# A change to a kernel

A Trainium2 kernel in Tile. Each change is traced through the code before it is run; then its result is given, and at the end why.

## The inputs

From the reference program:

~~~python
kernel_name = 'mk_gnn_preln_d2_gnn_r8_118a41'
~~~

The reference program's inputs, by name, type and shape:

~~~text
x: float32 [12500, 128]
src: int32 [200000]
dst: int32 [200000]
edge_attr_50: float32 [200000, 50]
L0_gnn_W_rel: float32 [128, 128]
L0_gnn_W_root: float32 [128, 128]
L0_gnn_b_rel: float32 [128]
L1_gnn_We1: float32 [50, 128]
L1_gnn_be1: float32 [128]
L1_gnn_We2: float32 [128, 128]
L1_gnn_be2: float32 [128]
L1_gnn_Wn1: float32 [128, 128]
L1_gnn_bn1: float32 [128]
L1_gnn_Wn2: float32 [128, 128]
L1_gnn_bn2: float32 [128]
~~~

## The kernel

This version passes the check below.

~~~python
import math
from contextlib import ExitStack
import concourse.bass as bass
import concourse.tile as tile
from concourse import mybir
from concourse.bass import ds
from concourse.masks import make_identity
from concourse._compat import with_exitstack
F32 = mybir.dt.float32
I32 = mybir.dt.int32
U8 = mybir.dt.uint8
AF = mybir.ActivationFunctionType
ALU = mybir.AluOpType
AX = mybir.AxisListType
PSUM = bass.MemoryType.PSUM
DRAM = bass.MemoryType.DRAM
P = 128
D = 128
GT = 8
GE = GT * P
W = 80
WG = 512
GL = 4
NB = 4
HB = 6
LB = 3
OB = 3
EG = 2
XB = 4
FB = 4
EP = 51
HELP = ((3, 4), (3, 5))
HC = (60, 56)
HW = 4
TABLE = 16512
HL = 16
EPS = 1e-5
def batches_of(n_nodes):
    batches = []
    n0 = 0
    while n0 < n_nodes:
        nt = min(NB, (n_nodes - n0) // P)
        rows = P if nt else n_nodes - n0
        nt = max(nt, 1)
        batches.append((n0, rows, nt))
        n0 += rows * nt
    return batches
def last_groups(n_nodes, n_edges):
    ng = -(-n_edges // GE)
    groups = []
    for end in range(NB * P, n_nodes + NB * P, NB * P):
        share = min(end / n_nodes, 1.0)
        edges = share * n_edges + 5 * math.sqrt(n_edges * share * (1 - share)) + 16
        groups.append(min(ng - 1, -(-math.ceil(edges) // GE) - 1))
    return groups
def helped(n_nodes, n_edges):
    ng = n_edges // GE
    nbt = len(last_groups(n_nodes, n_edges))
    layers = []
    for begin, (tiles, groups) in ((min(ng, -(-nbt // 2) + FB) + 1, HELP[0]), (1, HELP[1])):
        ends = [begin - 1 - -(i + 1) * groups // tiles for i in range(ng * tiles // groups)]
        slots = [ends[:i].count(e) for i, e in enumerate(ends)]
        layers.append((begin, [(e + HW, s, e) for s, e in zip(slots, ends) if e + HW < ng - 1]))
    return layers
def help_places(n_nodes, n_edges):
    places, begins, begin = [], [], 0
    for _, groups in helped(n_nodes, n_edges):
        begins.append(begin)
        places += [(j % P, begin + j // P) for j in range(len(groups))]
        begin += -(-max(len(groups), 1) // P)
    return places, begins + [begin]
def starts_needed(n_nodes, n_edges):
    ng = -(-n_edges // GE)
    need = [0] * ng
    for b, e in enumerate(last_groups(n_nodes, n_edges)):
        for g in range(e + 1, ng):
            need[g] = min((b + 1) * NB * P, n_nodes)
    return need
@with_exitstack
def kernel_body(
    ctx: ExitStack,
    tc: tile.TileContext,
    n_edges: int,
    x: bass.AP,
    src_t: bass.AP,
    dst_t: bass.AP,
    ef_t: bass.AP,
    need: bass.AP,
    help_t: bass.AP,
    w_rel_t: bass.AP,
    w_root_t: bass.AP,
    b_rel: bass.AP,
    we1: bass.AP,
    be1: bass.AP,
    we2: bass.AP,
    be2: bass.AP,
    wn1: bass.AP,
    bn1: bass.AP,
    wn2: bass.AP,
    bn2: bass.AP,
    out: bass.AP,
):
    nc = tc.nc
    N = x.shape[0]
    EF = we1.shape[0]
    assert EF <= EP == ef_t.shape[0]
    NT = src_t.shape[1]
    NG = NT // GT
    NW = -(-N // WG)
    assert NG <= 512 and N + W <= NW * WG
    ready = last_groups(N, n_edges)
    NBT = len(ready)
    batches = [(b * NB * P, min(NB, -(-(N - b * NB * P) // P))) for b in range(NBT)]
    FG = min(NG, -(-NBT // 2) + FB)
    places, blocks = help_places(N, n_edges)
    helps = [
        (layer, h, slot, e, begin, j)
        for layer, (begin, groups) in enumerate(helped(N, n_edges))
        for j, (h, slot, e) in enumerate(groups)
    ]
    helped_groups = [(layer, h) for layer, h, *_ in helps]
    def rows_of(ap, n0, rows, nt):
        return ap[n0 : n0 + rows * nt, :].rearrange("(t p) d -> p t d", p=rows)
    def all_rows(t, rows, nt):
        return t.unsqueeze(1).to_broadcast([P, NB, D])[:rows, :nt, :]
    const = ctx.enter_context(tc.tile_pool(name="const", bufs=1))
    dram = ctx.enter_context(tc.tile_pool(name="dram", bufs=1, space=DRAM))
    def single(shape, name, dtype=F32):
        return const.tile(shape, dtype, name=name)
    h0_d = dram.tile([N, D], F32, name="h0_d")
    h1_d = dram.tile([N, D], F32, name="h1_d")
    keep_d = dram.tile([N, D], F32, name="keep_d")
    both = single([P, 2 * NW * WG], "both")
    halves = both[:, : NW * WG], both[:, NW * WG :]
    agg = halves[1]
    keep = halves[0].rearrange("p (t d) -> p t d", d=D)
    both_b = both.bitcast(U8)
    src_sb = single([P, NT], "src_sb", I32)
    rel = single([P, NG, GT], "rel")
    base_i = single([1, NG], "base_i", I32)
    bad_i = single([1, 1], "bad_i", I32)
    w_root_sb, w_rel_sb = single([D, D], "w_root_sb"), single([D, D], "w_rel_sb")
    we1_sb, we2_sb = single([EF, D], "we1_sb"), single([D, D], "we2_sb")
    wn1_sb, wn2_sb = single([D, D], "wn1_sb"), single([D, D], "wn2_sb")
    be1_sb, bn1_sb = single([D, 1], "be1_sb"), single([D, 1], "bn1_sb")
    be2_sb = single([P, D], "be2_sb")
    b_rel_r, bn2_r = single([1, NB, D], "b_rel_r"), single([1, NB, D], "bn2_r")
    ident, iota = single([P, P], "ident"), single([P, WG], "iota")
    eps, ones_c, ones_r = single([P, 1], "eps"), single([P, 1], "ones_c"), single([1, P], "ones_r")
    zero = single([P, 1], "zero")
    with (
        tc.tile_pool(name="fast", bufs=1) as fp,
        tc.tile_pool(name="fast_ps", bufs=1, space=PSUM) as pp,
    ):
        def many(n, shape, name, dtype=F32):
            return [fp.tile(shape, dtype, name=f"{name}{i}") for i in range(n)]
        base_f, need_f, count = (many(1, [1, NG], n)[0] for n in ("base_f", "need_f", "count"))
        inside_n, = many(1, [P, 1], "inside_n")
        total, = many(1, [1, 2], "total")
        hs = many(HB, [P, GT, D], "hs")
        oh = many(OB, [P, GT, W], "oh")
        ef = many(2, [P, EG * GE], "ef")
        dst_i = ef[1][:, :NT].bitcast(I32).rearrange("p (g t) -> p g t", t=GT)
        hid = many(2, [P, GT * P], "hid")
        assert blocks[-1] <= GT
        help_i = hid[1][:, : blocks[-1] * P].bitcast(I32).rearrange("p (b i) -> p b i", i=P)
        st, mv = many(2, [P, NB, 6], "st"), many(2, [P, NB, 2], "mv")
        sd, rs, nm = many(2, [P, NB], "sd"), many(2, [P, NB], "rs"), many(2, [P, NB], "nm")
        stn, mvn = many(3, [P, NB, 6], "stn"), many(3, [P, NB, 2], "mvn")
        sdn, rsn, nmn = (many(3, [P, NB], n) for n in ("sdn", "rsn", "nmn"))
        xt = many(XB, [P, NB, D], "xt")
        hc = many(3, [P, P], "hc")
        hc_b = [t.bitcast(U8) for t in hc]
        help_at, = many(1, list(help_t.shape), "help_at", I32)
        h0 = many(3, [P, NB, D], "h0")
        h1 = h0[:2]
        hid2 = many(1, [P, NB * P], "hid2")
        assert NT <= EG * GE
        io_b, ap0, ap1, b3 = (pp.tile([P, WG], F32, name=f"bank{i}") for i in range(4))
        hp_b, wp_b = (pp.tile([P, 2 * WG], F32, name=f"pair{i}") for i in range(2))
        io, ap = io_b[:, :W], [ap0[:, :W], ap1[:, :W]]
        op = b3.rearrange("p (t d) -> p t d", d=D)
        wp = wp_b.rearrange("p (t d) -> p t d", d=D)
        tp = [wp_b[:, c : c + WG].rearrange("p (t d) -> p t d", d=P) for c in (0, WG)]
        b4 = hp_b[:, :WG]
        zero_b = io.bitcast(U8)[:, :4]
        AB = len(ap)
        V, A, T, G, S = nc.vector, nc.scalar, nc.tensor, nc.gpsimd, nc.sync
        sems, counts, seen, done = {}, {}, {}, {}
        def inc(ins, sem, by=1):
            if sem not in sems:
                sems[sem], counts[sem] = tc.alloc_semaphore(f"s_{sem}"), 0
            ins.then_inc(sems[sem], by)
            counts[sem] += by
            return sem, counts[sem]
        def at(engine, *needs):
            best = {}
            for need_ in needs:
                if need_ is not None:
                    best[need_[0]] = max(best.get(need_[0], 0), need_[1])
            for sem, n in best.items():
                if n > seen.get((engine.engine, sem), 0):
                    seen[engine.engine, sem] = n
                    engine.wait_ge(sems[sem], n)
        tiles_of = [min(GT, -(-(n_edges - g * GE) // P)) for g in range(NG)]
        def fetch(layer, g):
            k = layer * NG + g
            at(G, done["src", 0 if g < 8 else 1], done.get(("ap", k - (HB if g < NG - 8 else LB))))
            if layer:
                at(G, *(done["h1 out", b] for b in range(max(0, NBT - 2), NBT)))
            elif g >= FG:
                at(G, *(done["h0 out", b] for b in range(max(0, NBT - 3), NBT)))
            for t in range(tiles_of[g] - helped_groups.count((layer, g))):
                ins = G.indirect_dma_start(
                    out=hs[k % HB][:, t, :], out_offset=None,
                    in_=h1_d if layer else x if g < FG else h0_d,
                    in_offset=bass.IndirectOffsetOnAxis(
                        ap=src_sb[:, g * GT + t : g * GT + t + 1], axis=0
                    ),
                )
                done["hs", k] = inc(ins, f"hs{k % HB}", 16)
        def compare(layer, g):
            n = tiles_of[g]
            k = layer * NG + g
            at(V, done.get(("ap", k - OB)), done["rel"])
            return V.tensor_tensor(
                oh[k % OB][:, :n, :],
                io.unsqueeze(1).to_broadcast([P, n, W]),
                rel[:, g, :n].unsqueeze(2).to_broadcast([P, n, W]),
                ALU.is_equal,
            )
        def moments(xr, n, rows, st_, mv_, free):
            at(V, *free)
            for t in range(n):
                ins = V.bn_stats(st_[:rows, t, :], xr[:rows, t, :])
            at(V, inc(ins, "dve"))
            for t in range(n):
                ins = V.bn_aggr(mv_[:rows, t, :], st_[:rows, t, :])
            return inc(ins, "dve")
        def deviations(n, rows, mv_, sd_, ready_):
            at(A, ready_)
            ins = A.activation(sd_[:rows, :n], mv_[:rows, :n, 1], AF.Sqrt, bias=eps[:rows])
            return inc(ins, "act")
        def stats(xr, n, rows, st_, mv_, sd_, free):
            return deviations(n, rows, mv_, sd_, moments(xr, n, rows, st_, mv_, free))
        def scales(n, rows, mv_, sd_, rs_, nm_, ready_):
            at(V, ready_)
            ins = V.reciprocal(rs_[:rows, :n], sd_[:rows, :n])
            at(V, inc(ins, "dve"))
            ins = V.scalar_tensor_tensor(
                nm_[:rows, :n], mv_[:rows, :n, 0], -1.0, rs_[:rows, :n], op0=ALU.mult, op1=ALU.mult
            )
            return inc(ins, "dve")
        def normalized(h, xr, n, rows, rs_, nm_):
            for t in range(n):
                ins = A.activation(
                    h[:rows, t, :], xr[:rows, t, :], AF.Relu,
                    bias=nm_[:rows, t : t + 1], scale=rs_[:rows, t : t + 1],
                )
            return inc(ins, "act")
        pending, later, clock = [], [], [0]
        def push(unit):
            clock[0] += 1
            unit[0]()
            while pending:
                pending.pop()()
            pending.append(unit[1])
            while later and later[0][0] <= clock[0]:
                later.pop(0)[1]()
        def norm(g, c):
            n = min(NB, tiles_of[g] - c * NB)
            xr = hs[g % HB][:, c * NB : (c + 1) * NB, :]
            dev = []
            def first():
                dev.append(stats(xr, n, P, st[c], mv[c], sd[c], (done["hs", g], done.get(("h", c)))))
            def second():
                at(A, scales(n, P, mv[c], sd[c], rs[c], nm[c], *dev))
                done["h", c] = done["h of", g] = normalized(xr, xr, n, P, rs[c], nm[c])
            return first, second
        def load(g):
            n = min(EG, NG - g)
            e = ef[g // EG % 2]
            at(S, done.get(("hp", g - EG - 1)), done["inside"])
            ins = S.dma_start(out=e[:EP, : n * GE], in_=ef_t[:, g * GE : (g + n) * GE])
            done["ef", g // EG] = inc(ins, f"ef{g // EG % 2}", 16)
        def hidden(g):
            n = tiles_of[g] * P
            at(T, done["ef", g // EG], done.get(("hid", g - 1)), done["const"])
            e = ef[g // EG % 2][:EF, g % EG * GE : (g % EG + 1) * GE]
            for c in range(0, n, WG):
                m = min(WG, n - c)
                ins = T.matmul(hp_b[:, c : c + m], we1_sb, e[:, c : c + m], start=True, stop=True)
            done["hp", g] = inc(ins, "pe")
            at(A, done["hp", g], done.get(("wp", g - 2)), done["help"])
            ins = A.activation(hid[g % 2][:, :n], hp_b[:, :n], AF.Silu, bias=be1_sb)
            done["hid", g] = inc(ins, "act")
        def weigh(g):
            n = tiles_of[g]
            at(T, done["hid", g], done.get(("msg", g - 1)), done["keep", NBT - 1])
            if not g:
                at(T, *(done.get(("hx", k)) for k in range(NG)))
            for t in range(n):
                ins = T.matmul(
                    wp[:, t, :], hid[g % 2][:, t * P : (t + 1) * P], we2_sb, start=True, stop=True
                )
            done["wp", g] = inc(ins, "pe")
            compare(1, g)
            hook()
            at(V, done["wp", g])
            w, h = wp[:, :n, :], hs[(NG + g) % HB][:, :n, :]
            ins = V.tensor_add(w, w, be2_sb.unsqueeze(1).to_broadcast([P, n, D]))
            added = inc(ins, "dve")
            hook()
            at(V, added, done["hs", NG + g], done.get(("hx", NG + g)))
            done["msg", g] = inc(V.tensor_mul(h, w, h), "dve")
            hook()
        def scatter(layer, g):
            k = layer * NG + g
            if layer:
                at(T, done["msg", g])
            else:
                at(T, done["h of", g] if g < FG else done["hs", k], done["oh", k], done.get(("hx", k)))
            at(T, done.get(("add", k - AB)))
            for t in range(tiles_of[g]):
                ins = T.matmul(
                    ap[k % AB], hs[k % HB][:, t, :], oh[k % OB][:, t, :],
                    start=(t == 0), stop=(t == tiles_of[g] - 1),
                )
            done["ap", k] = inc(ins, "pe")
        firsts = {}
        def add(layer, g):
            k = layer * NG + g
            if g % GL == 0:
                _, firsts[k] = nc.values_load_multi_w_load_instructions(
                    base_i[0:1, g : min(g + GL, NG)],
                    engines=[mybir.EngineType.DVE], min_val=0, max_val=N - 1,
                    skip_runtime_bounds_check_because="targets are nodes",
                )
            at(V, done["ap", k], done.get(("add", k - 1)), *done["sums", layer])
            window = halves[1 - layer][:, ds(firsts[k - g % GL][g % GL], W)]
            done["add", k] = inc(V.tensor_add(window, window, ap[k % AB]), "dve")
            return done["add", k]
        def node_dma(b, sb, dram_, sem, load, second=None):
            n0, nt = batches[b]
            whole = min(nt, (N - n0) // P)
            if whole:
                parts = [(S, sb[:, :whole, :], rows_of(dram_, n0, P, whole))]
            else:
                parts = []
            if whole < nt:
                left = N - n0 - whole * P
                parts.append((second or S, sb[:left, whole, :], dram_[n0 + whole * P : N, :]))
            for engine, chip, memory in parts:
                o, i = (chip, memory) if load else (memory, chip)
                last = inc(engine.dma_start(out=o, in_=i), sem, 16)
            return last
        def node_load(b, dram_=x):
            at(S, done.get(("xt free", b % XB)))
            done["xt", b] = node_dma(b, xt[b % XB], dram_, f"xt{b % XB}", True)
        def node_first(b):
            n0, nt = batches[b]
            xr, h, i = xt[b % XB], h0[b % 3], b % 2
            dev = []
            def first():
                dev.append(
                    stats(xr, nt, P, stn[i], mvn[i], sdn[i], (done["xt", b], done.get(("h0", b - 2))))
                )
            def second():
                at(A, scales(nt, P, mvn[i], sdn[i], rsn[i], nmn[i], *dev))
                at(A, done.get(("h0 out", b - 3)), done.get(("turned", b - 3)))
                done["h0", b] = done["xt free", b % XB] = normalized(h, xr, nt, P, rsn[i], nmn[i])
                at(S, done["h0", b])
                done["h0 out", b] = node_dma(b, h, h0_d, f"h0out{b % 3}", False)
                if b + XB < NBT:
                    node_load(b + XB)
                at(T, done["h0", b], done.get(("table", b - 2)), done["ident"])
                for t in range(nt):
                    ins = T.transpose(tp[i][:, t, :], h[:, t, :], ident)
                done["turned", b] = inc(ins, "pe")
                later.append((clock[0] + 2, lambda: node_table(b, tp[i])))
            return first, second
        def node_table(b, turned):
            n0, nt = batches[b]
            m = nt * P
            at(A, done["turned", b])
            ins = A.copy(halves[0][:, n0 : n0 + m], turned.rearrange("p t d -> p (t d)")[:, :m])
            done["table", b] = inc(ins, "act")
        means = {}
        def node_sum(b):
            n0, nt = batches[b]
            at(T, done.get(("sent", b - 1)), done["const"], done["ones"], done["table", b])
            T.matmul(op[:, :nt, :], ones_r, b_rel_r[:, :nt, :], start=True, stop=False)
            for half, w_sb in zip(halves, (w_root_sb, w_rel_sb)):
                for t in range(nt):
                    s = n0 + t * P
                    ins = T.matmul(
                        op[:, t, :], half[:, s : s + P], w_sb,
                        start=False, stop=(half is agg and t == nt - 1),
                    )
                at(T, done["add", ready[b]])
            done["op", b] = inc(ins, "pe")
        def node_moments(b):
            n0, nt = batches[b]
            at(V, done["op", b], done["xt", b])
            o = op[:, :nt, :]
            ins = V.tensor_add(o, o, xt[b % XB][:, :nt, :])
            means[b] = moments(op, nt, P, stn[2], mvn[2], (inc(ins, "dve"), done.get(("h1", b - 1))))
            if b >= cleared:
                at(V, done["op", b], *done.get("columns", ()))
                ins = V.memset(halves[0][:, n0 : n0 + WG], 0.0)
                done["sums", 1].append(inc(ins, "dve"))
        def clear(b0, b1):
            at(A, done["op", b1 - 1], *done.get("columns", ()))
            s0, s1 = b0 * WG, b1 * WG
            ins = A.copy(halves[0][:, s0:s1], zero.to_broadcast([P, s1 - s0]))
            done["sums", 1].append(inc(ins, "act"))
        def node_deviations(b):
            means[b] = deviations(batches[b][1], P, mvn[2], sdn[2], means[b])
        def node_scales(b):
            means[b] = scales(batches[b][1], P, mvn[2], sdn[2], rsn[2], nmn[2], means[b])
        def node_norm(b):
            n0, nt = batches[b]
            at(A, means[b])
            if b < 2:
                at(A, *(done["h0 out", b] for b in range(max(0, NBT - 3), NBT)))
            else:
                at(A, done["h1 out", b - 2], done["keep", b - 2], done["h1 turned", b - 2])
            done["h1", b] = normalized(h1[b % 2], op, nt, P, rsn[2], nmn[2])
        def node_keep(b):
            n0, nt = batches[b]
            at(V, done["h1", b])
            ins = V.tensor_add(xt[b % XB][:, :nt, :], op[:, :nt, :], h1[b % 2][:, :nt, :])
            done["keep", b] = done["b3"] = inc(ins, "dve")
        def node_store(b):
            at(S, done["h1", b])
            if b == NBT - 1:
                at(A, done["h1", b])
            done["h1 out", b] = node_dma(b, h1[b % 2], h1_d, f"h1out{b % 2}", False, A)
            at(S, done["keep", b])
            kept = node_dma(b, xt[b % XB], keep_d, f"kept{b % XB}", False)
            done["kept", b] = done["xt free", b % XB] = kept
            if b + XB < NBT:
                node_load(b + XB)
        def node_turn(b):
            n0, nt = batches[b]
            at(T, done["h1", b], done["keep", b])
            for t in range(nt):
                ins = T.transpose(op[:, t, :], h1[b % 2][:, t, :], ident)
            done["h1 turned", b] = inc(ins, "pe")
        def node_send(b):
            n0, nt = batches[b]
            at(A, done["h1 turned", b])
            ins = A.copy(halves[1][:, n0 : n0 + nt * P], b3[:, : nt * P])
            done["sent", b] = done["b3"] = inc(ins, "act")
        def node_hidden(b):
            n0, nt = batches[b]
            m = nt * P
            at(T, done["add", NG + ready[b]], done["b3"], done["keep", NBT - 1])
            ins = T.matmul(b3[:, :m], wn1_sb, halves[0][:, n0 : n0 + m], start=True, stop=True)
            at(A, inc(ins, "pe"), done.get(("out mm", b - 1)))
            ins = A.activation(hid2[0][:, :m], b3[:, :m], AF.Silu, bias=bn1_sb)
            done["hid2", b] = done["b3"] = inc(ins, "act")
            if b + 2 < NBT:
                node_load(b + 2, keep_d)
        def node_out(b):
            n0, nt = batches[b]
            at(T, done["hid2", b], done["b3"])
            T.matmul(op[:, :nt, :], ones_r, bn2_r[:, :nt, :], start=True, stop=False)
            for t in range(nt):
                ins = T.matmul(
                    op[:, t, :], hid2[0][:, t * P : (t + 1) * P], wn2_sb,
                    start=False, stop=(t == nt - 1),
                )
            done["out mm", b] = inc(ins, "pe")
            at(V, done["out mm", b], done["xt", b])
            o = xt[b % XB][:, :nt, :]
            ins = V.tensor_add(o, op[:, :nt, :], o)
            done["ot", b] = done["b3"] = inc(ins, "dve")
        def node_out_store(b):
            at(S, done["ot", b])
            if b == NBT - 1:
                at(A, done["ot", b])
            out_done = node_dma(b, xt[b % XB], out, f"out{b % XB}", False, A)
            done["out", b] = done["xt free", b % XB] = out_done
        shares = {}
        def chunks(layer, g, engine):
            first, last = (0, HC[layer]) if engine is V else (HC[layer], P)
            for i, begin, end in shares.get((layer, g), ()):
                lo, hi = (first + round((last - first) * share / 4) * 4 for share in (begin, end))
                for c in range(lo, hi, HL):
                    yield i, c, min(c + HL, hi)
        def take(engine, chunk):
            i, lo, hi = chunk
            at(engine, done["help"])
            kind = mybir.EngineType.DVE if engine is V else mybir.EngineType.Activation
            row, block = places[i]
            _, columns = nc.values_load_multi_w_load_instructions(
                help_at[row : row + 1, block, lo:hi], engines=[kind],
                min_val=TABLE, max_val=TABLE + 4 * (NW * WG + N - 1),
                skip_runtime_bounds_check_because="sources are nodes",
            )
            return chunk, columns
        def put(engine, taken):
            (i, lo, hi), columns = taken
            kept = "sent" if helps[i][0] else "table"
            at(engine, done.get(("tile", i - 3)), *(done[kept, b] for b in range(NBT)))
            for c, place_ in zip(range(lo, hi), columns):
                to, column = hc_b[i % 3][:, 4 * c : 4 * c + 4], both_b[:, ds(place_ - TABLE, 4)]
                if engine is V:
                    ins = V.tensor_tensor(to, column, zero_b, ALU.bitwise_or)
                else:
                    ins = A.copy(to, column)
            done["columns", i, engine is V] = inc(ins, "dve" if engine is V else "act")
            done["columns"] = [done.get(("columns", i, kind)) for kind in (True, False)]
        def spread(layer, g):
            for taken in hooked:
                put(V, taken)
            hooked.clear()
            for engine, rest in ((V, hooks), (A, list(chunks(layer, g, A)))):
                for chunk in rest:
                    put(engine, take(engine, chunk))
            hooks.clear()
        hooks, hooked = [], []
        def hook():
            if hooks:
                hooked.append(take(V, hooks.pop(0)))
        def turn(i, layer):
            bank = b3[:, :P] if layer else tp[i % 2][:, 0, :]
            at(T, *(done["columns", i, kind] for kind in (True, False)))
            at(T, done["b3"] if layer else done.get(("placed", i - 2)), done["table", NBT - 1])
            done["tile", i] = inc(T.transpose(bank, hc[i % 3], ident), "pe")
        def place(i):
            layer, h, slot, *_ = helps[i]
            bank = b3[:, :P] if layer else tp[i % 2][:, 0, :]
            k = layer * NG + h
            at(A, done["tile", i], done.get(("ap", k - HB)))
            done["hx", k] = done["placed", i] = inc(A.copy(hs[k % HB][:, GT - 1 - slot, :], bank), "act")
            if layer:
                done["b3"] = done["placed", i]
        with tc.tile_critical():
            first = min(8, NG) * GT
            done["src", 0] = inc(S.dma_start(out=src_sb[:, :first], in_=src_t[:, :first]), "src0", 16)
            ins = S.dma_start(out=dst_i, in_=dst_t.rearrange("p (g t) -> p g t", t=GT))
            done["dst"] = inc(ins, "dst", 16)
            if first < NT:
                ins = S.dma_start(out=src_sb[:, first:], in_=src_t[:, first:])
            done["src", 1] = inc(ins, "src1", 16) if first < NT else done["src", 0]
            for b in range(min(XB, NBT)):
                node_load(b)
            done["need"] = inc(S.dma_start(out=need_f, in_=need), "need", 16)
            done["help"] = inc(S.dma_start(out=help_i, in_=help_t), "help", 16)
            for t, ap_ in (
                (w_root_sb, w_root_t), (b_rel_r, b_rel.unsqueeze(1).to_broadcast([1, NB, D])),
                (w_rel_sb, w_rel_t), (we1_sb, we1), (we2_sb, we2),
                (wn1_sb, wn1), (wn2_sb, wn2), (be1_sb, be1), (bn1_sb, bn1),
                (be2_sb, be2.to_broadcast([P, D])),
                (bn2_r, bn2.unsqueeze(1).to_broadcast([1, NB, D])),
            ):
                done["const"] = inc(S.dma_start(out=t, in_=ap_), "const", 16)
            ins = G.iota(
                iota, pattern=[[1, WG]], base=0, channel_multiplier=0,
                allow_small_or_imprecise_dtypes=True,
            )
            done["iota"] = inc(ins, "pool")
            at(G, inc(G.memset(ident, 0.0), "pool"))
            ins = G.affine_select(
                out=ident, in_=ident, compare_op=ALU.not_equal, fill=1.0, base=0,
                pattern=[[-1, P]], channel_multiplier=1,
            )
            done["ident"] = inc(ins, "pool")
            at(A, inc(V.memset(zero, 0.0), "dve"))
            ins = A.copy(halves[1], zero.to_broadcast([P, NW * WG]))
            done["sums", 0], done["sums", 1] = [inc(ins, "act")], []
            V.memset(eps, EPS)
            V.memset(ones_c, 1.0)
            done["ones"] = inc(V.memset(ones_r, 1.0), "dve")
            at(A, done["ones"])
            at(V, done["iota"])
            V.tensor_copy(io, iota[:, :W])
            at(V, done["help"])
            for layer, (begin, end) in enumerate(zip(blocks, blocks[1:])):
                ins = V.tensor_scalar(
                    help_at[:, begin:end, :], help_i[:, begin:end, :], 4.0,
                    float(TABLE + 4 * layer * NW * WG), op0=ALU.mult, op1=ALU.add,
                )
            done["help"] = inc(ins, "dve")
            at(V, done["dst"])
            V.tensor_copy(base_i, dst_i[0:1, :, 0])
            ins = V.tensor_copy(base_f, dst_i[0:1, :, 0])
            at(T, inc(ins, "dve"), done["ones"])
            ins = T.matmul(b4[:, :NG], ones_r, base_f, start=True, stop=True)
            base_ps = inc(ins, "pe")
            at(V, base_ps)
            ins = V.tensor_sub(rel, dst_i, b4[:, :NG].unsqueeze(2).to_broadcast([P, NG, GT]))
            done["rel"] = inc(ins, "dve")
            def check_a():
                room = ef[0][:, :NT].rearrange("p (g t) -> p g t", t=GT)
                at(V, done["rel"], done["need"])
                ins = V.tensor_scalar(room, rel, 0.0, None, op0=ALU.is_ge)
                at(V, inc(ins, "dve"))
                ins = V.scalar_tensor_tensor(room, rel, float(W), room, op0=ALU.is_lt, op1=ALU.mult)
                at(V, inc(ins, "dve"))
                V.tensor_reduce(inside_n, room, AX.XY, ALU.add)
                ins = V.tensor_tensor(count, base_f, need_f, ALU.is_lt)
                at(V, inc(ins, "dve"))
                ins = V.tensor_reduce(total[:, 1:2], count, AX.X, ALU.add)
                at(T, inc(ins, "dve"))
                ins = T.matmul(b4[0:1, :1], ones_c, inside_n, start=True, stop=True)
                done["inside"] = inc(ins, "pe")
            def check_b():
                at(V, done["inside"])
                ins = V.tensor_scalar(total[:, 0:1], b4[0:1, :1], -1.0, float(n_edges), op0=ALU.mult, op1=ALU.add)
                at(V, inc(ins, "dve"))
                ins = V.tensor_add(total[:, 0:1], total[:, 0:1], total[:, 1:2])
                at(V, inc(ins, "dve"))
                done["checked"] = inc(V.tensor_copy(bad_i, total[:, 0:1]), "dve")
            beside = {0: {}, 1: {}}
            def plan(layer, g, what):
                beside[layer].setdefault(min(max(g, 0), NG), []).append(what)
            cleared = NBT
            for layer, parts in (
                (0, (
                    (0, node_sum), (1, node_moments), (2, node_deviations), (3, node_scales),
                    (4, node_norm), (5, node_keep), (5, node_store), (5, node_turn), (6, node_send),
                )),
                (1, ((0, node_hidden), (1, node_out), (2, node_out_store))),
            ):
                begin = 0 if layer else FG
                for b in range(NBT):
                    begin = max(begin, ready[b] + 1)
                    if not layer and begin > NG - 6:
                        cleared = min(cleared, b)
                    for i, part in parts:
                        if not layer and begin > NG - 9:
                            i //= 3
                        plan(layer, begin + i, lambda b=b, part=part: part(b))
                    begin += i
            for i in range(4):
                b0, b1 = (cleared * j // 4 for j in (i, i + 1))
                if b0 < b1:
                    plan(0, NG - 5 + i, lambda b0=b0, b1=b1: clear(b0, b1))
            for b in range(min(XB, NBT)):
                plan(0, -(-NBT // 2) + 1, lambda b=b: node_load(b))
            for b in range(min(2, NBT)):
                plan(1, ready[0] - 1, lambda b=b: node_load(b, keep_d))
            placed = {}
            for i, (layer, h, _, e, begin, j) in enumerate(helps):
                tiles, groups = HELP[layer]
                for g in range(begin, e + 1):
                    lo, hi = (min(max((g + d - begin) * tiles / groups - j, 0), 1) for d in (0, 1))
                    if lo < hi:
                        shares.setdefault((layer, g), []).append((i, lo, hi))
                plan(layer, e + 1, lambda i=i, layer=layer: turn(i, layer))
                if layer:
                    placed[e + 1] = i
                else:
                    plan(0, e + 2, lambda i=i: place(i))
            plan(0, FG, check_a)
            plan(0, FG + 1, check_b)
            for g in range(0, min(2 * EG, NG), EG):
                plan(0, max(NG - 8, FG + 2), lambda g=g: load(g))
            for g in range(min(2, NG)):
                plan(0, max(NG - 7, FG + 2), lambda g=g: hidden(g))
            nothing = (lambda: None, lambda: None)
            for layer in range(2):
                fetch(layer, 0)
                if layer:
                    weigh(0)
                else:
                    done["oh", 0] = inc(compare(0, 0), "dve")
                for g in range(NG):
                    k = layer * NG + g
                    if g + 1 < NG:
                        fetch(layer, g + 1)
                    if not layer:
                        hooks.extend(chunks(0, g, V))
                        if g + 1 < NG:
                            compared = compare(0, g + 1)
                            hook()
                            if not g:
                                done["oh", 1] = inc(compared, "dve")
                        if g < FG:
                            if 2 * g < NBT:
                                push(node_first(2 * g))
                            for c in range(-(-tiles_of[g] // NB)):
                                push(norm(g, c))
                            push(node_first(2 * g + 1) if 2 * g + 1 < NBT else nothing)
                        if g:
                            done["oh", k + 1] = add(0, g - 1)
                        scatter(0, g)
                    else:
                        if g:
                            add(1, g - 1)
                        if 2 * EG <= g + 3 < NG and (g + 3) % EG == 0:
                            load(g + 3)
                        if g + 2 < NG:
                            hidden(g + 2)
                        scatter(1, g)
                        hooks.extend(chunks(1, g, V))
                        if g + 1 < NG:
                            weigh(g + 1)
                    for what in beside[layer].get(g, ()):
                        what()
                    spread(layer, g)
                    if layer and g in placed:
                        place(placed[g])
                add(layer, NG - 1)
                for what in beside[layer].get(NG, ()):
                    what()
            G.drain()
            for b in range(max(0, NBT - XB), NBT):
                at(S, done["out", b])
    with (
        tc.tile_pool(name="slow", bufs=1) as sp,
        tc.tile_pool(name="slow_ps", bufs=1, space=PSUM) as pp,
    ):
        def norm_relu(xt, rows, nt):
            st = sp.tile([P, NB, 6], F32, name="st")
            mv = sp.tile([P, NB, 2], F32, name="mv")
            for t in range(nt):
                nc.vector.bn_stats(st[:rows, t, :], xt[:rows, t, :])
                nc.vector.bn_aggr(mv[:rows, t, :], st[:rows, t, :])
            sd = sp.tile([P, NB], F32, name="sd")
            nc.scalar.activation(sd[:rows, :nt], mv[:rows, :nt, 1], AF.Sqrt, bias=eps[:rows])
            rs = sp.tile([P, NB], F32, name="rs")
            nc.vector.reciprocal(rs[:rows, :nt], sd[:rows, :nt])
            nm = sp.tile([P, NB], F32, name="nm")
            nc.vector.scalar_tensor_tensor(
                nm[:rows, :nt], mv[:rows, :nt, 0], -1.0, rs[:rows, :nt], op0=ALU.mult, op1=ALU.mult
            )
            h = sp.tile([P, NB, D], F32, name="h")
            for t in range(nt):
                nc.scalar.activation(
                    h[:rows, t, :], xt[:rows, t, :], AF.Relu,
                    bias=nm[:rows, t : t + 1], scale=rs[:rows, t : t + 1],
                )
            return h
        def all_edges(h_d, weighted):
            nc.vector.memset(agg, 0.0)
            with tc.For_i(0, NG, 1) as g:
                idx = sp.tile([P, GT], I32, name="idx")
                nc.sync.dma_start(out=idx, in_=src_t[:, ds(g * GT, GT)])
                to_i = sp.tile([P, GT], I32, name="to_i")
                nc.sync.dma_start(out=to_i, in_=dst_t[:, ds(g * GT, GT)])
                to = sp.tile([P, GT], F32, name="to")
                nc.vector.tensor_copy(to, to_i)
                hs = sp.tile([P, GT, D], F32, name="hs")
                for t in range(GT):
                    nc.gpsimd.indirect_dma_start(
                        out=hs[:, t, :], out_offset=None, in_=h_d,
                        in_offset=bass.IndirectOffsetOnAxis(ap=idx[:, t : t + 1], axis=0),
                    )
                if weighted:
                    ef = sp.tile([EF, GE], F32, name="ef")
                    nc.sync.dma_start(out=ef, in_=ef_t[:EF, ds(g * GE, GE)])
                    for c in range(0, GT, NB):
                        hp = pp.tile([P, NB * P], F32, name="hp")
                        nc.tensor.matmul(
                            hp, we1_sb, ef[:, c * P : (c + NB) * P], start=True, stop=True
                        )
                        hid = sp.tile([P, NB * P], F32, name="hid")
                        nc.scalar.activation(hid, hp, AF.Silu, bias=be1_sb)
                        wp = pp.tile([P, NB, D], F32, name="wp")
                        for t in range(NB):
                            nc.tensor.matmul(
                                wp[:, t, :], hid[:, t * P : (t + 1) * P], we2_sb,
                                start=True, stop=True,
                            )
                        msg = sp.tile([P, NB, D], F32, name="msg")
                        nc.vector.tensor_add(msg, wp, all_rows(be2_sb, P, NB))
                        nc.vector.tensor_mul(hs[:, c : c + NB, :], msg, hs[:, c : c + NB, :])
                for w in range(NW):
                    off = sp.tile([P, GT], F32, name="off")
                    nc.vector.tensor_scalar_add(off, to, float(-w * WG))
                    oh = sp.tile([P, GT, WG], F32, name="oh")
                    nc.vector.tensor_tensor(
                        oh,
                        iota.unsqueeze(1).to_broadcast([P, GT, WG]),
                        off.unsqueeze(2).to_broadcast([P, GT, WG]),
                        ALU.is_equal,
                    )
                    ap = pp.tile([P, WG], F32, name="ap")
                    for t in range(GT):
                        nc.tensor.matmul(
                            ap, hs[:, t, :], oh[:, t, :], start=(t == 0), stop=(t == GT - 1)
                        )
                    part = agg[:, w * WG : (w + 1) * WG]
                    nc.vector.tensor_add(part, part, ap)
        bad = nc.values_load(bad_i[0:1, 0:1], min_val=0, max_val=NT * P + NG)
        with tc.If(bad > 0):
            for n0, rows, nt in batches_of(N):
                xt = sp.tile([P, NB, D], F32, name="xt")
                nc.sync.dma_start(out=xt[:rows, :nt, :], in_=rows_of(x, n0, rows, nt))
                h = norm_relu(xt, rows, nt)
                nc.sync.dma_start(out=rows_of(h0_d, n0, rows, nt), in_=h[:rows, :nt, :])
                tp = pp.tile([P, NB, P], F32, name="tp")
                for t in range(nt):
                    nc.tensor.transpose(tp[:, t, :rows], h[:rows, t, :], ident[:rows, :rows])
                hT = sp.tile([P, NB, P], F32, name="hT")
                nc.scalar.copy(hT[:, :nt, :rows], tp[:, :nt, :rows])
                rp = pp.tile([P, NB, D], F32, name="rp")
                nc.tensor.matmul(
                    rp[:rows, :nt, :], ones_r[:, :rows], b_rel_r[:, :nt, :], start=True, stop=False
                )
                for t in range(nt):
                    nc.tensor.matmul(
                        rp[:rows, t, :], hT[:, t, :rows], w_root_sb, start=False, stop=(t == nt - 1)
                    )
                nc.vector.tensor_add(
                    keep[:rows, n0 // P : n0 // P + nt, :], rp[:rows, :nt, :], xt[:rows, :nt, :]
                )
            all_edges(h0_d, False)
            for n0, rows, nt in batches_of(N):
                op = pp.tile([P, NB, D], F32, name="op")
                for t in range(nt):
                    s = n0 + t * rows
                    nc.tensor.matmul(
                        op[:rows, t, :], agg[:, s : s + rows], w_rel_sb, start=True, stop=True
                    )
                kt = keep[:rows, n0 // P : n0 // P + nt, :]
                nc.vector.tensor_add(kt, op[:rows, :nt, :], kt)
                h = norm_relu(keep[:, n0 // P : n0 // P + nt, :], rows, nt)
                nc.sync.dma_start(out=rows_of(h1_d, n0, rows, nt), in_=h[:rows, :nt, :])
                nc.vector.tensor_add(kt, kt, h[:rows, :nt, :])
            all_edges(h1_d, True)
            for n0, rows, nt in batches_of(N):
                m = rows * nt
                hp = pp.tile([P, NB * P], F32, name="hp")
                nc.tensor.matmul(hp[:, :m], wn1_sb, agg[:, n0 : n0 + m], start=True, stop=True)
                hid = sp.tile([P, NB * P], F32, name="hid")
                nc.scalar.activation(hid[:, :m], hp[:, :m], AF.Silu, bias=bn1_sb)
                op = pp.tile([P, NB, D], F32, name="op")
                nc.tensor.matmul(
                    op[:rows, :nt, :], ones_r[:, :rows], bn2_r[:, :nt, :], start=True, stop=False
                )
                for t in range(nt):
                    nc.tensor.matmul(
                        op[:rows, t, :], hid[:, t * rows : (t + 1) * rows], wn2_sb,
                        start=False, stop=(t == nt - 1),
                    )
                ot = sp.tile([P, NB, D], F32, name="ot")
                nc.vector.tensor_add(
                    ot[:rows, :nt, :], op[:rows, :nt, :], keep[:rows, n0 // P : n0 // P + nt, :]
                )
                nc.sync.dma_start(out=rows_of(out, n0, rows, nt), in_=ot[:rows, :nt, :])
def kernel(**inputs):
    import numpy as np
    import concourse.bacc as bacc
    from concourse.bass_utils import run_bass_kernel_spmd
    a = {k: np.asarray(v) for k, v in inputs.items()}
    n_edges = a["src"].shape[0]
    pad = -n_edges % GE
    def by_tile(v, fill):
        return np.pad(v, (0, pad), constant_values=fill).reshape(-1, P).T
    helps = [
        (h + 1) * GT - 1 - slot
        for _, groups in helped(a["x"].shape[0], n_edges)
        for h, slot, _ in groups
    ]
    places, blocks = help_places(a["x"].shape[0], n_edges)
    help_t = np.zeros((P, blocks[-1], P), np.int32)
    for place, t in zip(places, helps):
        help_t[place] = a["src"][t * P : (t + 1) * P]
    arrays = {
        "x": a["x"],
        "src_t": by_tile(a["src"], 0),
        "dst_t": by_tile(a["dst"], -1),
        "ef_t": np.pad(a["edge_attr_50"].T, ((0, EP - a["edge_attr_50"].shape[1]), (0, pad))),
        "need": np.array([starts_needed(a["x"].shape[0], n_edges)], np.float32),
        "help_t": help_t,
        "w_rel_t": a["L0_gnn_W_rel"].T,
        "w_root_t": a["L0_gnn_W_root"].T,
        "b_rel": a["L0_gnn_b_rel"].reshape(1, -1),
        "we1": a["L1_gnn_We1"],
        "be1": a["L1_gnn_be1"].reshape(-1, 1),
        "we2": a["L1_gnn_We2"],
        "be2": a["L1_gnn_be2"].reshape(1, -1),
        "wn1": a["L1_gnn_Wn1"],
        "bn1": a["L1_gnn_bn1"].reshape(-1, 1),
        "wn2": a["L1_gnn_Wn2"],
        "bn2": a["L1_gnn_bn2"].reshape(1, -1),
    }
    arrays = {f"in_{k}": np.ascontiguousarray(v) for k, v in arrays.items()}
    nc = bacc.Bacc("TRN2", target_bir_lowering=False, num_devices=1)
    args = [
        nc.dram_tensor(k, v.shape, mybir.dt.from_np(v.dtype), kind="ExternalInput").ap()
        for k, v in arrays.items()
    ]
    args.append(nc.dram_tensor("out_x", a["x"].shape, F32, kind="ExternalOutput").ap())
    with tile.TileContext(nc) as tc:
        kernel_body(tc, n_edges, *args)
    r = run_bass_kernel_spmd(nc, [arrays], core_ids=[0])
    return r.results[0]["out_x"]
~~~

## The check

Each version is built for the chip and then run in the instruction-level simulator with its race detector on. The run must end, and the outputs must be finite and agree with the reference within bounds. A version can fail by a data race, a semaphore race, a deadlock, NaN or inf, wrong values, a read of memory that it has not written, or a refusal by the build. The simulator fills memory that was never written with NaN and refuses most reads of bytes that still belong to an earlier tile. Tile gives a tile its slot at its first write; tiles of one tag take their slots in the order in which the code first writes them, while other ready work may be reordered; a deadlock over slots is found when the kernel is built.

## Change 1, to the kernel above

~~~diff
--- before.py
+++ after.py
@@ -29,8 +29,8 @@
 XB = 4
 FB = 4
 EP = 51
-HELP = ((3, 4), (3, 5))
-HC = (60, 56)
+HELP = ((6, 5), (19, 20))
+HC = ((56, 116), (60, 128))
 HW = 4
 TABLE = 16512
 HL = 16
@@ -286,6 +286,8 @@
         def hidden(g):
             n = tiles_of[g] * P
             at(T, done["ef", g // EG], done.get(("hid", g - 1)), done["const"])
+            if g < 2:
+                at(T, done.get(("emptied", done.get("moved"))))
             e = ef[g // EG % 2][:EF, g % EG * GE : (g % EG + 1) * GE]
             for c in range(0, n, WG):
                 m = min(WG, n - c)
@@ -484,7 +486,8 @@
             done["out", b] = done["xt free", b % XB] = out_done
         shares = {}
         def chunks(layer, g, engine):
-            first, last = (0, HC[layer]) if engine is V else (HC[layer], P)
+            bounds = (0, *HC[layer], P)
+            first, last = bounds[(V, A, T).index(engine) :][:2]
             for i, begin, end in shares.get((layer, g), ()):
                 lo, hi = (first + round((last - first) * share / 4) * 4 for share in (begin, end))
                 for c in range(lo, hi, HL):
@@ -492,7 +495,7 @@
         def take(engine, chunk):
             i, lo, hi = chunk
             at(engine, done["help"])
-            kind = mybir.EngineType.DVE if engine is V else mybir.EngineType.Activation
+            kind = engine.engine
             row, block = places[i]
             _, columns = nc.values_load_multi_w_load_instructions(
                 help_at[row : row + 1, block, lo:hi], engines=[kind],
@@ -512,6 +515,23 @@
                     ins = A.copy(to, column)
             done["columns", i, engine is V] = inc(ins, "dve" if engine is V else "act")
             done["columns"] = [done.get(("columns", i, kind)) for kind in (True, False)]
+        moved = []
+        def move(taken):
+            (i, lo, hi), columns = taken
+            n = done["moved"] = done.get("moved", 0) + 1
+            bank = hp_b[:, n % 2 * WG :][:, : hi - lo]
+            at(T, done.get(("emptied", n - 2)), *(done["table", b] for b in range(NBT)))
+            for c, place_ in enumerate(columns):
+                column = both_b[:, ds(place_ - TABLE, 4)].bitcast(F32)
+                ins = T.matmul(bank[:, c : c + 1], ident, column, start=True, stop=True)
+            moved.append((n, i, lo, hi, bank, inc(ins, "pe")))
+        def empty():
+            for n, i, lo, hi, bank, full in moved:
+                at(A, full, done.get(("tile", i - 3)))
+                done["emptied", n] = inc(A.copy(hc[i % 3][:, lo:hi], bank), "act")
+                done["columns", i, False] = done["emptied", n]
+                done["columns"] = [done.get(("columns", i, kind)) for kind in (True, False)]
+            moved.clear()
         def spread(layer, g):
             for taken in hooked:
                 put(V, taken)
@@ -520,6 +540,8 @@
                 for chunk in rest:
                     put(engine, take(engine, chunk))
             hooks.clear()
+            for chunk in chunks(layer, g, T):
+                move(take(T, chunk))
         hooks, hooked = [], []
         def hook():
             if hooks:
@@ -660,7 +682,7 @@
             for g in range(0, min(2 * EG, NG), EG):
                 plan(0, max(NG - 8, FG + 2), lambda g=g: load(g))
             for g in range(min(2, NG)):
-                plan(0, max(NG - 7, FG + 2), lambda g=g: hidden(g))
+                plan(0, max(NG - 4, FG + 2), lambda g=g: hidden(g))
             nothing = (lambda: None, lambda: None)
             for layer in range(2):
                 fetch(layer, 0)
@@ -699,6 +721,7 @@
                         hooks.extend(chunks(1, g, V))
                         if g + 1 < NG:
                             weigh(g + 1)
+                    empty()
                     for what in beside[layer].get(g, ()):
                         what()
                     spread(layer, g)
~~~

### Trace

1. Hunks in order.
- `HELP` becomes 6 tiles per 5 groups (layer 0) and 19 per 20 (layer 1): alters `ends`, `slots`, `helps`, `blocks`, `shares`, and the `hs` slots that are filled by `place`.
- `HC` becomes pairs: column bounds of `hc` per engine.
- `hidden`: TensorE waits on the latest `"emptied"` for g < 2; touches `hp_b`, semaphore `act`.
- `chunks`: three ranges, for V, A, T.
- `take`: `kind = engine.engine`, so register loads also go to TensorE.
- New `move`: matmuls from `both` at a register offset into `hp_b`; `pe`. New `empty`: ScalarE copy `hp_b` to `hc[i % 3]`; `act`.
- `spread` calls `move`; the loop calls `empty()` before `beside`.
- `hidden(0)`, `hidden(1)` move from NG-7 to NG-4.

2. Ranges. Layer 0: bounds (0, 56, 116, 128): V 0..56, A 56..116, T 116..128. Layer 1: (0, 60, 128, 128): T has first = last = 128, `range(lo, hi, HL)` is empty, so `move` runs only in layer 0. The three ranges cover all 128 columns; shares from 0 to 1 telescope because the rounding formula is the same at a shared end.

3. Layer 0 schedule. `begin - 1 - -(i + 1) * 5 // 6` equals B - 1 + ceil(5(i+1)/6). For i = 0..6: B, B+1, B+2, B+3, B+4, B+4, B+5. Slots: 0,0,0,0,0,1,0. Tiles 4 and 5 both help group B+8 and land in `hs[..][:, 7]` and `[:, 6]`; `fetch` skips `helped_groups.count` = 2 tiles, and the host picks `(h + 1) * GT - 1 - slot`. These agree. Shares at group B+d cover 1.2d..1.2(d+1): tile 0 whole at B; tile 1 has 0..0.2 at B and 0.2..1 at B+1; tile 5 has 0..1 at B+4. TensorE's columns for tile 1: round(0.6)*4 = 4, so 116..120 at B and 120..128 at B+1.

4. Is the column complete before `turn`? Tile i's last `move` is issued in `spread(0, e)`. At e+1 `empty()` runs before `beside`, sets `done["columns", i, False]` to its copy, and `turn(i)` waits on it. That `act` count is above the count of ScalarE's earlier `put` copies of tile i. If tile i has no TensorE chunk at e, the later `put(A)` sets the entry, again with a higher count. The last e satisfies e + 4 < NG - 1, so e ≤ NG-6 and the final `empty` falls at NG-5 inside the loop.

5. Three `hc` buffers: are they enough at 1.2 tiles per group? `put` and `empty` wait through `done.get(("tile", i - 3))`, which is silent if `turn(i-3)` is not yet traced. Tile i first appears at group B + floor(i/1.2); `turn(i-3)` is at e+1 = B + ceil(5(i-2)/6). i=3: first at B+2, turn(0) at B+1. i=4: B+3 against B+2. i=5: B+4 against B+3. i=6: B+5 against B+4. i=7: B+5 against turn(4) at B+5. i=8: B+6 against B+5. For i=7, `turn` is in `beside`, which precedes `spread`, where `put(V)` and `put(A)` are issued; `hook` only loads registers. `empty` for tile 7 comes at B+6. The wait exists in every residue. Floating-point slivers of a share round to zero columns and yield no chunk.

6. Layer 1, 0.95 tiles per group from begin 1: e = ceil(20(i+1)/19): 2, 3, ..., tile 18 at 20, tile 19 at 22. All ends are distinct, so `placed[e + 1] = i` loses none. Tile 3 starts at 1 + floor(3/0.95) = 4; `turn(0)` is at 3. `place` runs at e+1, its reader `weigh(h)` at e+3 finds `"hx"` set.

7. Two turns in one group, layer 0. At B+5 the plan list holds `place(3)`, `turn(4)`, `turn(5)` in order of i. `turn(4)` writes `tp[0]` after `("placed", 2)`, set at B+4; `turn(5)` writes `tp[1]` after `("placed", 3)`, set just before. At B+6: `place(4)`, `place(5)`, `turn(6)`, which needs `("placed", 4)`: set. `done["hx", k]` ends as the later copy's count; `scatter` for B+8 is traced two groups later. `place` waits `("ap", k - 6)` = group e-2, traced long before.

8. `move` banks. `hp_b` is two banks; n=1 uses offset 512, n=2 offset 0, alternating. The overwrite guard is `done.get(("emptied", n - 2))`. That is missing only if three moves fall in one `spread`. A TensorE share is at most 12 columns, under HL = 16, so one chunk per share. Shares per group: intervals [0,1.2], [1.2,2.4], [2.4,3.6], [3.6,4.8], [4.8,6] each touch two tiles. At most two moves per group, on different banks, and both are emptied at the next group before its `spread`. ScalarE reads bank n only after `full`, the increment on the last matmul; the Trainium skill's TensorE page states that matmuls complete in program order. Each column is its own `start=True, stop=True` write; per the PSUM page the flag clears bits and leaves data, so earlier columns stay.

9. Other users of `hp_b`. `b4` is bank 0. `check_a` at FG writes `b4[0:1, :1]`; `check_b` at FG+1 reads it on VectorE. B = FG+1 (both are min(ng, ceil(nbt/2)+4), assuming the floor and ceiling of the group count do not bind). The first `move`s are in `spread(0, B)`, after `check_b` is traced: n=1 writes bank 1, n=2 (tile 1, columns 116..120) writes bank 0, columns 0..3, all partitions. Column 0 of partition 0 is exactly `b4[0:1, :1]`.

10. What orders that matmul behind VectorE's `tensor_scalar(total[:, 0:1], b4[0:1, :1], ...)`? `move` waits on `("emptied", 0)`, which is None, and on `"table"` (`act`); `take` waits on `"help"`, an early `dve` count. `done["checked"]` is never waited on by TensorE. TensorE's earlier waits in group B: `scatter(0, B)` waits `("oh", B)`, the `add(0, B-2)` issued in group B-1, and `("add", B-2)`, both before `check_b`. In `beside[0][B]` the node parts are planned first: `node_sum(0)` at max(FG, ready[0]+1), `node_moments(0)` one later; `node_turn(0)` is five later, beyond B. `node_sum` waits `("add", ready[b])` with ready[b] ≤ B-1, issued before `check_b` in the same group. No `turn` exists before B+1. ScalarE gives no path: the tables predate FG+1. So VectorE's read of `b4` and TensorE's write to the same word have no chain between them. In the earlier version the next write was `hidden(0)` at NG-7, behind many `add` waits.

11. Remaining places. `hidden(0)` at NG-4 waits the last `"emptied"` from NG-5. `clear` at NG-5 waits `done["columns"]`, refreshed by `empty()` just before; moves read the table until their `full`, which that copy follows, and earlier matmuls finish earlier. `hid[1]` still waits `"help"`. Whether the builder accepts a register-offset, bitcast moving operand of one column on TensorE, the Trainium skill does not say. `blocks[-1] <= GT` depends on NG, which is not worked out here.

12. Weighing. The buffer rotation, slots and bank alternation close. The second `move`, at group FG+1, writes the PSUM word that `check_b` reads, with no semaphore between TensorE and VectorE; the missing order holds on every schedule, and it is the first use of `move` on bank 0. A refusal of the new matmul operand would come earlier but is not supported by any printed line. The forecast is a data race on `hp_b` bank 0.

Verdict before the run: it fails with a data race (chance of passing: 17 in 100).

### Result

The version failed with a data race.

~~~text
PsumBankConflict: PSUM bank conflict (core 0): PE WRITE(pair0_150) and the earlier DVE READ(pair0_150) both use PSUM bank 4, partitions 0-31, and nothing orders them: the earlier instruction is DVE instruction #649 and engine PE is only synchronized with DVE instructions through #637.
Prior Instruction I-2555 : DVE TensorScalarPtr wait:S[s_pe]>=46 out=[dt.float32@total0_95_set:[[2, 1], [1, 1]]] in=[dt.float32@pair0_150_set:[[1024, 1], [1, 1]], -1, 200000] op0=AluOpType.mult reverse0=False op1=AluOpType.add reverse1=False apply_transpose=False is_tensor_scalar_addr=False is_scalar_tensor_tensor=False is_tensor_tensor_scan=False negate_second_output=False  update:S[s_dve]++1
Current Instruction I-3004 :  PE Matmult out=[dt.float32@pair0_150_set:[[1024, 128], [1, 1]]] in=[dt.float32@both_63_set:R[PE_tmp_180170][[25600, 128], [1, 1]], dt.float32@ident_79_set:[[128, 128], [1, 128]]] start_tensor_calc=True stop_tensor_calc=True tile_size=(128, 128) tile_position=(0, 0) 
~~~

## Trying a fix

Step 10 already found this fault. DVE #649, with scale -1 and 200000, is the `tensor_scalar` in `check_b`; the PE Matmult into `pair0` is `move` with n = 2, on bank 4. TensorE's wait must cover `done["checked"]`, which counts that read.

~~~diff
--- before.py
+++ after.py
@@ -521,5 +521,5 @@
             n = done["moved"] = done.get("moved", 0) + 1
             bank = hp_b[:, n % 2 * WG :][:, : hi - lo]
-            at(T, done.get(("emptied", n - 2)), *(done["table", b] for b in range(NBT)))
+            at(T, done.get(("emptied", n - 2)), done["checked"], *(done["table", b] for b in range(NBT)))
             for c, place_ in enumerate(columns):
                 column = both_b[:, ds(place_ - TABLE, 4)].bitcast(F32)
~~~

`check_b` runs from `beside` before `spread` calls `move` in that group, so `done["checked"]` exists, and its count is above that of the read. VectorE's work up to it needs only earlier TensorE work, so no deadlock arises. Later moves find the count already seen. Bank reuse, `hidden` and `clear` are ordered through `emptied`. The remaining risk is a later fault that this early stop hid, such as in the denser layer 1 schedule. Chance of passing: 83 in 100.

The patched version passed the check.

The run confirms that with `done["checked"]` in the wait of `move` the build and the simulation end with no race and with values within bounds; the patched version was not run on a chip. The patch cures the fault. It orders slightly more than needed: the first `move`, on the other bank, now also waits for all of `check_b`. No part of the change is given up.

## Why change 1 failed

The rule comes from the message and from the Trainium skill's page "PSUM — Partial Sum Buffer": two engines on one bank and quadrant need a semaphore between them. Before the change, waits on later `add` counts gave `hidden(0)` that order.

A chip is exposed too (not run): an overlap raises `PSUM_COLLISION`, and an early write replaces the edge count that feeds `bad_i`.

The trace in hindsight. Steps 9 and 10 decided it.

Step 4's bound "e ≤ NG-6" holds but is loose by one, and its "falls at NG-5" is false: `helped` uses `n_edges // GE` = 195 for 200000 edges, while NG = 196, so e ≤ 189 = NG-7 and the last copy by `empty` falls at NG-6. Step 11's "from NG-5" carries the same error, and so does its "refreshed by `empty()` just before": at NG-5 `empty` has nothing left to copy, and `clear` waits on the entry set at NG-6.

Step 8's "missing only if three moves fall in one `spread`" leaves out n = 1 and n = 2, for which `done.get(("emptied", n - 2))` is None, as step 10 says of n = 2.

Step 9 assumed B = FG+1. The row of `both` in the message, 25600 elements, gives NW = 25; NBT is the same ceiling of N / 512, so it is 25 and FG is 17, far below 195 groups, and the minimum does not bind. The build accepted the register-offset matmul operand and `blocks[-1] <= GT`, the doubts of step 11. The trace named no second fault, and the run of the patched version showed none.

To carry over. When a change gives a hand-synchronized PSUM bank a new or earlier access, list every alias of that bank, one-off checks included, and find the semaphore order that puts it behind the last earlier access to the same quadrants by each other engine. A `done.get` guard that is empty on the first trips orders nothing there.
